# A change to a kernel

A Trainium2 kernel in Tile for eight cores. Each change is traced through the code before it is run; then its result is given, and at the end why.

## The inputs

From the reference program:

~~~python
kernel_name = 'mk_xattn_seq_d2_seqx_r4_65101f'
~~~

The reference program's inputs, by name, type and shape, before any split over the cores:

~~~text
x: bfloat16 [32, 128, 1024]
ctx_4096: bfloat16 [32, 128, 1024]
mask_Bx1x4096_ff1: bfloat16 [32, 1, 1024]
L0_xattn_W_in: bfloat16 [384, 128]
L0_xattn_b_in: bfloat16 [384]
L0_xattn_W_out: bfloat16 [128, 128]
L0_xattn_b_out: bfloat16 [128]
L1_xattn_W1: bfloat16 [6, 6]
L1_xattn_g1: bfloat16 [6]
L1_xattn_b1: bfloat16 [6]
L1_xattn_W2: bfloat16 [3, 6]
L1_xattn_g2: bfloat16 [3]
L1_xattn_b2: bfloat16 [3]
L1_xattn_W3: bfloat16 [1, 3]
L1_xattn_g3: bfloat16 [1]
L1_xattn_b3: bfloat16 [1]
~~~

## The kernel

This version passes the check below.

~~~python
import numpy as np
from concourse import mybir
DT = mybir.dt
F32, BF16, F16, U16, I32 = DT.float32, DT.bfloat16, DT.float16, DT.uint16, DT.int32
ALU = mybir.AluOpType
ACT = mybir.ActivationFunctionType
AX = mybir.AxisListType
NCORE = 8
NB = 4
C = 128
T = 1024
NT = 8
K = 30
NSEG = 32
EPS = 1e-5
TINY = 1e-20
NEG = -1e9
GROUPS = [list(range(NCORE))]
def input_shard_spec():
    ax = ("core_a", "core_b", "hbm")
    return {
        "x": (ax, None, None),
        "ctx_4096": (ax, None, None),
        "mask_Bx1x4096_ff1": (ax, None, None),
    }
def kernel(tc, ins, outs):
    nc = tc.nc
    V, S, G, PE, SY = nc.vector, nc.scalar, nc.gpsimd, nc.tensor, nc.sync
    x_d, ctx_d, mask_d = ins["x"], ins["ctx_4096"], ins["mask_Bx1x4096_ff1"]
    out_d = outs[0]
    ident_np = np.eye(128, dtype=np.float32)
    p = np.arange(128)
    u = np.arange(144)
    sel_np = np.zeros((128, 3, 144), np.float32)
    for c in range(3):
        sel_np[:, c, :] = (u[None, :] == (16 * (p // 16) + 16)[:, None]) & (p % 16 == c)[:, None]
    nege_np = np.zeros((128, 3, K), np.float32)
    for c in range(3):
        nege_np[c, c, :] = -1.0
    const_np = np.concatenate([ident_np, sel_np.reshape(128, -1), nege_np.reshape(128, -1)], axis=1)
    ident_dram = nc.inline_tensor(ident_np, name="c_ident")
    const_dram = nc.inline_tensor(const_np, name="c_const")
    with (
        tc.sbuf_pool(name="const", bufs=1) as cp,
        tc.sbuf_pool(name="keep", bufs=1) as kp,
    ):
        ip_cm = tc.sbuf_pool(name="inp", bufs=1)
        ip = ip_cm.__enter__()
        top = kp.tile([128, NB * NT, 32], F32, name="top")
        h1s = kp.tile([128, 6, NB * 240], F32, name="h1s")
        xTs = kp.tile([128, NB, 32, 128], BF16, name="xTs")
        stf = kp.tile([128, 3, NB, 6], F32, name="stf")
        crs = kp.tile([128, 3, NB], F32, name="crs")
        xn = kp.tile([128, NB, T], BF16, name="xn")
        mhalf = ip.tile([128, 128], BF16, name="mhalf")
        V.memset(mhalf[:], -0.5)
        ctxb = ip.tile([128, NB, T], BF16, name="ctxb")
        for h in range(2):
            (SY, S)[h].dma_start(out=ctxb[:, 0, h * 512:(h + 1) * 512], in_=ctx_d[0, :, h * 512:(h + 1) * 512])
        table = ip.tile([128, NB, T], BF16, name="table")
        V.memset(table[:], 0.0)
        keys = []
        for i in range(3):
            kt = ip.tile([128, T], I32, name=f"key{i}")
            G.iota(kt[:], [[1, T]], base=0, channel_multiplier=0)
            keys.append(kt)
        constb = cp.tile([128, 128 + 3 * 144 + 3 * K], BF16, name="constb")
        G.dma_start(out=constb[:], in_=const_dram[:, :])
        ident = constb[:, 0:128]
        def sel(c, n):
            o = 128 + c * 144 + 16 - n
            return constb[:, o:o + 128]
        def nege(c):
            o = 128 + 3 * 144 + c * K
            return constb[0:3, o:o + K]
        winb = ip.tile([128, 3, 128], BF16, name="winb")
        SY.dma_start(out=winb[:], in_=ins["L0_xattn_W_in"][:, :].rearrange("(a o) c -> o a c", a=3))
        woutb = ip.tile([128, 128], BF16, name="woutb")
        SY.dma_start(out=woutb[:], in_=ins["L0_xattn_W_out"][:, :])
        brow = ip.tile([1, 512], BF16, name="brow")
        SY.dma_start(out=brow[0:1, 0:384], in_=ins["L0_xattn_b_in"][:].unsqueeze(0))
        SY.dma_start(out=brow[0:1, 384:512], in_=ins["L0_xattn_b_out"][:].unsqueeze(0))
        maskrow = ip.tile([1, NB * T], BF16, name="maskrow")
        SY.dma_start(out=maskrow[:], in_=mask_d[:, :, :].rearrange("b o t -> o (b t)"))
        SY.dma_start(out=ctxb[:, 1, :], in_=ctx_d[1, :, :])
        for g in range(8):
            SY.dma_start(
                out=table[16 * g:16 * g + 3, :, :],
                in_=ctx_d[:, 0:3, :].rearrange("b c t -> c b t"),
            )
        identf = ip.tile([128, 128], F32, name="identf")
        SY.dma_start(out=identf[:], in_=ident_dram[:, :])
        prm_row = ip.tile([1, 80], BF16, name="prm_row")
        offs = {}
        o = 0
        for nm in ("W1", "g1", "b1", "W2", "g2", "b2", "W3", "g3", "b3"):
            d = ins["L1_xattn_" + nm]
            fl = d[:, :].flatten() if len(d.shape) == 2 else d[:]
            n = fl.shape[0]
            SY.dma_start(out=prm_row[0:1, o:o + n], in_=fl.unsqueeze(0))
            offs[nm] = o
            o += n
        for b in range(2, NB):
            SY.dma_start(out=ctxb[:, b, :], in_=ctx_d[b, :, :])
        ones_f = cp.tile([128, 128], F32, name="ones_f")
        V.memset(ones_f[:], 1.0 / 128.0)
        ones_b = cp.tile([1, 128], BF16, name="ones_b")
        V.memset(ones_b[:], 1.0)
        mhalf_t = cp.tile([128, 1], F32, name="mhalf_t")
        V.memset(mhalf_t[:], -0.5)
        prm = cp.tile([128, 80], F32, name="prm")
        wT = ip.tile([128, 4, 128], BF16, name="wT")
        wpad = ip.tile([128, 2, 2, 128], BF16, name="wpad")
        bcol = ip.tile([128, 5], F32, name="bcol")
        bvb = ip.tile([128, 1], BF16, name="bvb")
        bhl = ip.tile([1, 2, 128], BF16, name="bhl")
        bpad = ip.tile([1, 4, 128], BF16, name="bpad")
        e17 = ip.tile([1, 128], BF16, name="e17")
        maskcol = ip.tile([128, NB * 8], F32, name="maskcol")
        w1p = ip.tile([128, 6, 3], F32, name="w1p")
        rs = ip.tile([128, 6], F32, name="rs")
        wid1 = [ip.tile([128, 6, 128], F32 if c == 0 else F16, name=f"wid1_{c}") for c in range(3)]
        wid2 = cp.tile([128, 21, 128], BF16, name="wid2")
        V.memset(wpad[:], 0.0)
        V.memset(bpad[:], 0.0)
        V.memset(e17[:], 0.0)
        V.memset(e17[0:1, :].rearrange("p (j d) -> p j d", j=4)[:, :, 17:18], 1.0)
        bp = bpad[:].rearrange("p a (j d) -> p a j d", j=4)
        V.tensor_scalar(bp[:, 0:2, :, 0:16], brow[0:1, 0:128].rearrange("p (a j d) -> p a j d", a=2, j=4),
                        0.25, None, op0=ALU.mult)
        V.memset(bp[:, 0:2, :, 17:18], 1.0)
        V.tensor_copy(bp[:, 2:4, :, 0:16], brow[0:1, 128:256].rearrange("p (a j d) -> p a j d", a=2, j=4))
        V.memset(bp[:, 2:4, :, 16:17], 1.0)
        with tc.psum_pool(name="ps0", bufs=2) as pp0:
            pr = pp0.tile([128, 80], F32, name="pr")
            PE.matmul(pr[:, 0:o], ones_b[:], prm_row[:, 0:o], start=True, stop=True)
            V.tensor_copy(prm[:, 0:o], pr[:, 0:o])
            wt = pp0.tile([128, 4, 128], BF16, name="wt")
            for a in range(3):
                PE.transpose(wt[:, a, :], winb[:, a, :], ident)
            PE.transpose(wt[:, 3, :], woutb[:], ident)
            V.tensor_copy(wT[:], wt[:])
            for a in range(2):
                V.tensor_scalar(
                    wpad[:, a, :, :].rearrange("p g (j d) -> p g j d", j=4)[:, :, :, 0:16],
                    wT[:, a, :].rearrange("p (g j d) -> p g j d", g=2, j=4),
                    0.25 if a == 0 else 1.0, None, op0=ALU.mult)
            bc = pp0.tile([128, 512], F32, name="bc")
            for a in range(4):
                PE.matmul(bc[:, a:a + 1], bpad[0:1, a, :], ones_b[0:1, 0:1], start=True, stop=True)
            PE.matmul(bc[:, 4:5], brow[0:1, 256:384], ones_b[0:1, 0:1], start=True, stop=True)
            for i in range(NB * 8):
                PE.matmul(bc[:, 8 + i:9 + i], maskrow[0:1, i * 128:(i + 1) * 128], ones_b[0:1, 0:1],
                          start=True, stop=True)
            V.tensor_copy(bcol[:], bc[:, 0:5])
            V.tensor_copy(bvb[:], bc[:, 4:5])
            V.tensor_copy(maskcol[:], bc[:, 8:8 + NB * 8])
            bo = pp0.tile([1, 128], F32, name="bo")
            PE.matmul(bo[:], bvb[:], wT[:, 3, :], start=True, stop=False)
            PE.matmul(bo[:], ones_b[0:1, 0:1], brow[0:1, 384:512], start=False, stop=True)
            V.tensor_copy(bhl[:, 0, :], bo[:])
            V.tensor_tensor(bhl[:, 1, :], bo[:], bhl[:, 0, :], op=ALU.subtract)
        w1v = prm[:, offs["W1"]:offs["W1"] + 36].rearrange("p (j c) -> p j c", j=6)
        V.tensor_reduce(rs[:], w1v[:, :, 3:6], axis=AX.X, op=ALU.add)
        V.tensor_tensor(w1p[:], w1v[:, :, 0:3], w1v[:, :, 3:6], op=ALU.add)
        V.tensor_scalar(rs[:], rs[:], 1.0 / 3.0, None, op0=ALU.mult)
        V.tensor_tensor(w1p[:], w1p[:], rs[:].unsqueeze(2).to_broadcast([128, 6, 3]), op=ALU.subtract)
        V.tensor_scalar(w1p[:, :, 1:3], w1p[:, :, 1:3], 2.0, None, op0=ALU.mult)
        w1q = ip.tile([128, 6, 6], F32, name="w1q")
        V.tensor_tensor(w1q[:, :, 0:3], w1p[:], w1p[:], op=ALU.mult)
        for i, (c, d) in enumerate(((0, 1), (0, 2), (1, 2))):
            V.scalar_tensor_tensor(w1q[:, :, 3 + i], w1p[:, :, c], 2.0, w1p[:, :, d], op0=ALU.mult, op1=ALU.mult)
        def build_wid1():
            for c in range(3):
                for j in range(6):
                    G.tensor_scalar(wid1[c][:, j, :], identf[:], w1p[:, j, c:c + 1], None, op0=ALU.mult)
        def build_wid2():
            for i in range(18):
                G.tensor_scalar(wid2[:, i, :], ident, prm[:, offs["W2"] + i:offs["W2"] + i + 1], None, op0=ALU.mult)
            for i in range(3):
                G.tensor_scalar(wid2[:, 18 + i, :], ident, prm[:, offs["W3"] + i:offs["W3"] + i + 1], None,
                                op0=ALU.mult)
        def exchange(nm, mine, n, pool):
            every = pool.tile([128, NCORE, n], F32, name="ev_" + nm)
            with tc.collective(replica_groups=GROUPS, shared_outs=[every[:]], sems=1) as cc:
                (recv,) = cc.sems
                inc = cc.remote_dma_broadcast_einops(every[:], mine, remote_sem=recv, repeat="R p f -> S p R f")
                cc.wait_inc(recv, inc, acquire=[every[:]])
            return every
        def total(nm, every, n, pool):
            tot = pool.tile([128, n], F32, name="tot_" + nm)
            V.tensor_reduce(tot[:], every[:].rearrange("p r f -> p f r"), axis=AX.X, op=ALU.add)
            return tot
        def affine(nm, mean, e2, n, pool, goff, boff):
            var = pool.tile([128, n], F32, name="var_" + nm)
            V.tensor_tensor(var[:], mean, mean, op=ALU.mult)
            V.tensor_tensor(var[:], e2, var[:], op=ALU.subtract)
            V.tensor_scalar(var[:], var[:], 0.0, EPS, op0=ALU.max, op1=ALU.add)
            a = pool.tile([128, n], F32, name="a_" + nm)
            bb = pool.tile([128, n], F32, name="bb_" + nm)
            G.tensor_tensor(a[:], var[:], mhalf_t[:].to_broadcast([128, n]), op=ALU.pow)
            V.tensor_tensor(a[:], a[:], prm[:, goff:goff + n], op=ALU.mult)
            V.tensor_tensor(bb[:], mean, a[:], op=ALU.mult)
            V.tensor_tensor(bb[:], prm[:, boff:boff + n], bb[:], op=ALU.subtract)
            return a, bb
        def bn_coef(nm, mv, n, pool, psp, goff, boff):
            mine = pool.tile([128, 2, n], F32, name="mine_" + nm)
            V.tensor_copy(mine[:, 0, :], mv[:, :, 0])
            V.tensor_tensor(mine[:, 1, :], mv[:, :, 0], mv[:, :, 0], op=ALU.mult)
            V.tensor_tensor(mine[:, 1, :], mine[:, 1, :], mv[:, :, 1], op=ALU.add)
            ps = psp.tile([128, 2 * n], F32, name="bnp")
            PE.matmul(ps[:], ones_f[:], mine[:].rearrange("p a n -> p (a n)"), start=True, stop=True)
            snd = pool.tile([128, 2 * n], F32, name="snd_" + nm)
            V.tensor_scalar(snd[:], ps[:], 1.0 / NCORE, None, op0=ALU.mult)
            tot = total(nm, exchange(nm, snd[:], 2 * n, pool), 2 * n, pool)
            return affine(nm, tot[:, 0:n], tot[:, n:2 * n], n, pool, goff, boff)
        def bn_moments(mom, psp, tag):
            mvf = kp.tile([128, 3, 2], F32, name="mvf")
            for c in range(3):
                V.bn_aggr(mvf[:, c, :], stf[:, c])
            V.tensor_copy(mom[:, 0:3], mvf[:, :, 0])
            V.tensor_tensor(mom[:, 3:6], mvf[:, :, 0], mvf[:, :, 0], op=ALU.mult)
            V.tensor_tensor(mom[:, 3:6], mom[:, 3:6], mvf[:, :, 1], op=ALU.add)
            V.tensor_reduce(mom[:, 6:9], crs[:], axis=AX.X, op=ALU.add)
            V.tensor_scalar(mom[:, 6:9], mom[:, 6:9], 1.0 / (NB * 240), None, op0=ALU.mult)
            ps = psp.tile([128, 9], F32, name=tag)
            PE.matmul(ps[:], ones_f[:], mom[:], start=True, stop=True)
            snd = kp.tile([128, 9], F32, name="snd_1")
            V.tensor_scalar(snd[:], ps[:], 1.0 / NCORE, None, op0=ALU.mult)
            return exchange("b1", snd[:], 9, kp)
        def bn1_finish(every):
            tot = total("b1", every, 9, kp)
            pm = kp.tile([128, 6, 3], F32, name="pm1")
            pe = kp.tile([128, 6, 6], F32, name="pe1")
            mean = kp.tile([128, 6], F32, name="mean1")
            e2 = kp.tile([128, 6], F32, name="e21")
            V.tensor_tensor(pm[:], w1p[:], tot[:, 0:3].unsqueeze(1).to_broadcast([128, 6, 3]), op=ALU.mult)
            V.tensor_tensor(pe[:], w1q[:], tot[:, 3:9].unsqueeze(1).to_broadcast([128, 6, 6]), op=ALU.mult)
            V.tensor_reduce(mean[:], pm[:], axis=AX.X, op=ALU.add)
            V.tensor_reduce(e2[:], pe[:], axis=AX.X, op=ALU.add)
            return affine("b1", mean[:], e2[:], 6, kp, offs["g1"], offs["b1"])
        with (
            tc.sbuf_pool(name="w1", bufs=1) as wp1,
            tc.sbuf_pool(name="w2", bufs=2) as wp,
            tc.sbuf_pool(name="w3", bufs=3) as wp3,
            tc.psum_pool(name="psc", bufs=2) as psc,
            tc.psum_pool(name="psm", bufs=3) as psm,
            tc.psum_pool(name="psa", bufs=3) as psa,
        ):
            sqs, xbs, gts = {}, {}, {}
            wsel = wp1.tile([96, 128], BF16, name="wsel")
            V.memset(wsel[:], 0.0)
            for i in range(3):
                V.memset(wsel[32 * i:32 * i + 1, :], 1.0)
            nm = wp1.tile([128, 4, 2, 128], BF16, name="nm")
            V.memset(nm[:], 0.0)
            vas = [wp1.tile([128, 4, 8, 17], BF16, name=f"va{i}") for i in range(2)]
            for va in vas:
                V.memset(va[:, :, :, 16:17], 1.0)
            def prep(b):
                sq = wp1.tile([128, T], F32, name="sq")
                hi = wp.tile([128, T], BF16, name="sqhi")
                lo = wp.tile([128, T], BF16, name="sqlo")
                S.activation(hi[:], ctxb[:, b, :], ACT.Square)
                S.activation(sq[:], ctxb[:, b, :], ACT.Square)
                (V if b == 0 else G).tensor_tensor(lo[:], sq[:], hi[:], op=ALU.subtract)
                xb = wp.tile([128, T], BF16, name="xb")
                SY.dma_start(out=xb[:], in_=x_d[b, :, :])
                xbs[b] = xb
                if b == 0:
                    sqs[b] = [(mhalf[:], hi), (mhalf[:], lo)]
                    return
                parts = wp.tile([96, T], BF16, name="parts")
                nsq = wp1.tile([128, T], F32, name="sq")
                for h in range(2):
                    sl = slice(h * 512, (h + 1) * 512)
                    ps = psm.tile([128, 512], F32, name="m")
                    PE.matmul(ps[:], mhalf[:], hi[:, sl], start=True, stop=False)
                    PE.matmul(ps[:], mhalf[:], lo[:, sl], start=False, stop=True)
                    S.activation(parts[:, sl], ps[0:96, :], ACT.Copy)
                    S.activation(nsq[0:96, sl], ps[0:96, :], ACT.Copy)
                for i in (1, 2):
                    r = slice(0, 96 - 32 * i)
                    G.tensor_tensor(nsq[r, :], nsq[r, :], parts[r, :], op=ALU.subtract)
                    S.activation(parts[r, :], nsq[r, :], ACT.Copy)
                sqs[b] = [(wsel[:], parts)]
            def score(Ti):
                b, t = divmod(Ti, NT)
                lhs = ctxb[:, b, t * 128:(t + 1) * 128]
                pss = []
                for h in range(2):
                    ps = psc.tile([128, 512], F32, name="sc")
                    sl = slice(h * 512, (h + 1) * 512)
                    for i, (w, rows) in enumerate(sqs[b]):
                        PE.matmul(ps[:], w, rows[:, sl], start=(i == 0), stop=False)
                    PE.matmul(ps[:], lhs, ctxb[:, b, sl], start=False, stop=True)
                    pss.append(ps)
                return pss
            def make_keys(Ti, pss):
                kh = keys[Ti % 3][:].bitcast(F16)[:, 1::2]
                nb_ = wp3.tile([128, 1], F32, name="nb_")
                m8 = wp3.tile([128, 8], F32, name="m8")
                V.max(m8[:], pss[0][:, 0::4])
                V.tensor_scalar(nb_[:], m8[:, 3:4], -1.0, 2.0 ** -13, op0=ALU.mult, op1=ALU.add)
                for h in range(2):
                    S.activation(kh[:, h * 512:(h + 1) * 512], pss[h][:], ACT.Identity, bias=nb_[:])
            def select(Ti):
                kf = keys[Ti % 3][:].bitcast(F32)
                cand = wp3.tile([128, 264], F32, name="cand")
                cv = cand[:, 8:264].rearrange("p (r s) -> p r s", r=8)
                for j in range(NSEG):
                    V.max(cv[:, :, j], kf[:, j::NSEG])
                V.max(cand[:, 0:8], cand[:, 8 + 96:264])
                cur = cand[:, 0:104]
                for r in range(4):
                    tp = top[:, Ti, 8 * r:8 * r + 8]
                    V.max(tp, cur)
                    if r < 3:
                        V.match_replace(cur, tp, cur, -3.0e38)
            def gather(b, c4):
                if c4 == 0:
                    gts[b] = wp1.tile([128, 4, 960], BF16, name="gt")
                idx = wp.tile([128, 2, K], U16, name="idx")
                T0 = b * NT + 2 * c4
                G.tensor_copy(idx[:], top[:, T0:T0 + 2, :].bitcast(U16)[:, :, 0:2 * K:2])
                G.indirect_copy(
                    gts[b][:, c4, :],
                    table[:, b, :],
                    idx[:].rearrange("p a k -> p (a k)"),
                    i_know_this_is_slow=True)
            def relative(b, c, plane, p0, p1):
                gv = gts[b][:].rearrange("p c (i n) -> p c i n", n=16)
                for n in range(16):
                    PE.matmul(plane[:, p0 * 60:p1 * 60], sel(c, n), gv[:, p0:p1, :, n], start=(n == 0), stop=False)
                for t in range(2 * p0, 2 * p1):
                    PE.matmul(plane[:, t * K:(t + 1) * K], ctxb[0:3, b, t * 128:(t + 1) * 128], nege(c),
                              start=False, stop=(t == 2 * p1 - 1))
            def features(b):
                last = b == NB - 1
                f1 = lambda nm, k=1, dt=F32: wp1.tile([128, k, 240], dt, name=nm)
                xyz = f1("xyz", 3)
                sqr = f1("sqr", 3)
                def take(c, plane):
                    S.activation(sqr[:, c, :], plane, ACT.Square)
                    S.activation(xyz[:, c, :], plane, ACT.Copy)
                if last:
                    pa = psc.tile([128, 512], F32, name="sc")
                    pb_ = psc.tile([128, 512], F32, name="sc")
                    planes = [pa[:, 0:240], pa[:, 240:480], pb_[:, 0:240]]
                    for c in range(3):
                        relative(b, c, planes[c], 0, 3)
                    yield
                    for c in range(3):
                        relative(b, c, planes[c], 3, 4)
                    for c in range(3):
                        take(c, planes[c])
                else:
                    for c in range(3):
                        pl = psm.tile([128, 240], F32, name="m")
                        relative(b, c, pl[:], 0, 4)
                        take(c, pl[:])
                        if c:
                            yield
                s2 = f1("s2", 2)
                G.tensor_tensor(s2[:, 1, :], sqr[:, 0, :], sqr[:, 1, :], op=ALU.add)
                G.tensor_tensor(s2[:, 0, :], s2[:, 1, :], sqr[:, 2, :], op=ALU.add)
                sc = f1("scl", 2)
                G.tensor_scalar(sc[:], s2[:], TINY, None, op0=ALU.max)
                rt = f1("rt", 2)
                if last:
                    S.preload_act_table_set("sqrt_and_others")
                    S.activation(rt[:], sc[:], ACT.Sqrt)
                else:
                    S.preload_act_table_set("natural_log_exp_and_others")
                    S.activation(sc[:], sc[:], ACT.Ln)
                    S.activation(rt[:], sc[:], ACT.Exp, scale=0.5)
                    yield
                yz = f1("yz", 2)
                xp = f1("xp")
                V.scalar_tensor_tensor(yz[:, 0, :], s2[:, 0, :], TINY, xyz[:, 2, :], op0=ALU.is_ge, op1=ALU.mult)
                V.scalar_tensor_tensor(yz[:, 1, :], s2[:, 1, :], TINY, xyz[:, 1, :], op0=ALU.is_ge, op1=ALU.mult)
                V.scalar_tensor_tensor(xp[:, 0, :], s2[:, 1, :], TINY, xyz[:, 0, :], op0=ALU.is_ge, op1=ALU.mult)
                ax = f1("ax")
                S.activation(ax[:], xp[:], ACT.Abs)
                den = f1("sqr", 3)
                G.tensor_tensor(den[:, 0, :], rt[:, 0, :], rt[:, 1, :], op=ALU.add)
                G.tensor_tensor(den[:, 1, :], rt[:, 1, :], ax[:, 0, :], op=ALU.add)
                rd = f1("scl", 2)
                if last:
                    V.reciprocal(rd[:], den[:, 0:2, :])
                else:
                    S.activation(rd[:], den[:, 0:2, :], ACT.Ln)
                    S.activation(rd[:], rd[:], ACT.Exp, scale=-1.0)
                aa = f1("aa", 2, F16)
                (V if last else G).tensor_tensor(rd[:], yz[:], rd[:], op=ALU.mult)
                S.activation(aa[:], rd[:], ACT.Arctan)
                ge = f1("ge", 1, DT.int32)
                V.tensor_scalar(ge[:], xp[:], 0.0, None, op0=ALU.is_ge)
                hs = f1("hs")
                V.tensor_scalar(hs[:, 0, :], yz[:, 1, :], 0.0, 0.5, op0=ALU.is_ge, op1=ALU.subtract)
                if not last:
                    yield
                ph = f1("ph", 1, F16)
                V.scalar_tensor_tensor(ph[:, 0, :], hs[:, 0, :], float(np.pi), aa[:, 1, :], op0=ALU.mult,
                                       op1=ALU.subtract)
                V.copy_predicated(ph[:, 0, :], ge[:, 0, :], aa[:, 1, :])
                fp = [rt[:, 0, :], aa[:, 0, :], ph[:, 0, :]]
                for c in range(3):
                    V.bn_stats(stf[:, c, b, :], fp[c])
                for i, (c, d) in enumerate(((0, 1), (0, 2), (1, 2))):
                    V.scalar_tensor_tensor(xyz[:, i, :], fp[c], 1.0, fp[d], op0=ALU.mult, op1=ALU.mult,
                                           accum_out=crs[:, i, b:b + 1])
                if last:
                    f3.extend(fp)
                    return
                yield
                if b == 0:
                    yield
                layer1(b, fp)
            def layer1(b, fp):
                for jj in range(3):
                    hp = psm.tile([128, 2, 240], F32, name="m")
                    for j2 in range(2):
                        for c in range(3):
                            PE.matmul(hp[:, j2, :], wid1[c][:, 2 * jj + j2, :], fp[c],
                                      start=(c == 0), stop=(c == 2))
                    S.activation(h1s[:, 2 * jj:2 * jj + 2, b * 240:(b + 1) * 240], hp[:], ACT.Copy)
            def attention(b):
                zs = wp1.tile([128, T], F32, name="zs")
                zst = wp.tile([128, 2, 6], F32, name="zst")
                nrow = wp1.tile([1, T], BF16, name="nrow")
                G.tensor_scalar(nrow[:], maskrow[0:1, b * T:(b + 1) * T], 0.0, NEG, op0=ALU.is_le, op1=ALU.mult)
                for hf in range(2):
                    tok = slice(hf * 512, (hf + 1) * 512)
                    gl = slice(b * T + hf * 512, b * T + hf * 512 + 512)
                    cx = ctxb[:, b, tok]
                    qT = wp1.tile([128, 2, 512], BF16, name="qT")
                    kT = wp1.tile([128, 2, 512], BF16, name="kT")
                    q2T = wp1.tile([128, 2, 512], BF16, name="q2T")
                    for g in range(2):
                        ps = psm.tile([128, 512], F32, name="m")
                        PE.matmul(ps[:], wpad[:, 0, g, :], cx, start=True, stop=True)
                        S.activation(qT[:, g, :], ps[:], ACT.Identity, bias=bcol[:, g:g + 1])
                        ps = psm.tile([128, 512], F32, name="m")
                        PE.matmul(ps[:], wpad[:, 1, g, :], cx, start=True, stop=False)
                        PE.matmul(ps[:], e17[:], nrow[0:1, tok], start=False, stop=True)
                        S.activation(kT[:, g, :], ps[:], ACT.Identity, bias=bcol[:, 2 + g:3 + g])
                    va = vas[hf]
                    ps = psm.tile([128, 4, 128], F32, name="m")
                    for pr_ in range(4):
                        PE.matmul(ps[:, pr_, :], ctxb[:, b, hf * 512 + pr_ * 128:hf * 512 + (pr_ + 1) * 128],
                                  wT[:, 2, :], start=True, stop=True)
                    S.activation(va[:, :, :, 0:16], ps[:].rearrange("p a (h d) -> p a h d", h=8), ACT.Copy)
                    def tiles(lhs, rhs, j):
                        dst = psa.tile([128, 4, 2, 64], F32, name="att")
                        r = slice(32 * j, 32 * j + 32)
                        for pr_ in range(4):
                            for g in range(2):
                                for c2 in range(2):
                                    cs = slice(pr_ * 128 + c2 * 64, pr_ * 128 + c2 * 64 + 64)
                                    PE.matmul(dst[64 * c2:64 * c2 + 64, pr_, g, :], lhs[r, g, cs], rhs[r, g, cs],
                                              start=True, stop=True, tile_position=(32 * j, 64 * c2))
                        return dst
                    early = [tiles(qT, kT, j) for j in range(3)]
                    yield
                    for j in range(4):
                        V.tensor_reduce(nm[:, :, :, 32 * j + 16], early[j][:], axis=AX.X, op=ALU.max, negate=True)
                        if j == 0:
                            early.append(tiles(qT, kT, 3))
                    for g in range(2):
                        ps = psm.tile([128, 512], F32, name="m")
                        PE.matmul(ps[:], wpad[:, 0, g, :], cx, start=True, stop=False)
                        for pr_ in range(4):
                            PE.matmul(ps[:, pr_ * 128:(pr_ + 1) * 128], nm[:, pr_, g, :], ident,
                                      start=False, stop=(pr_ == 3))
                        S.activation(q2T[:, g, :], ps[:], ACT.Identity, bias=bcol[:, g:g + 1])
                    yield
                    pT = wp1.tile([128, 4, 4, 2, 64], BF16, name="pT")
                    for j in range(4):
                        tj = tiles(kT, q2T, j)
                        S.activation(pT[:, j], tj[:], ACT.Exp)
                    on = wp.tile([128, 4, 8, 16], BF16, name="on")
                    obs = []
                    for p2 in range(2):
                        ob = psm.tile([128, 2, 8, 17], F32, name="m")
                        for pi in range(2):
                            pr_ = 2 * p2 + pi
                            for h in range(8):
                                for c2 in range(2):
                                    r = slice(64 * c2, 64 * c2 + 64)
                                    PE.matmul(ob[r, pi, h, :], pT[r, h % 4, pr_, h // 4, :], va[r, pr_, h, :],
                                              start=True, stop=True, tile_position=(64 * c2, 64 * c2))
                        obs.append(ob)
                    yield
                    for p2 in range(2):
                        ob = obs[p2]
                        rc = wp.tile([128, 2, 8, 1], F32, name="rc")
                        V.tensor_scalar(rc[:], ob[:, :, :, 16:17], 1e-30, None, op0=ALU.max)
                        V.reciprocal(rc[:], rc[:])
                        mc = maskcol[:, b * 8 + hf * 4 + 2 * p2:b * 8 + hf * 4 + 2 * p2 + 2]
                        V.tensor_tensor(rc[:, :, :, 0], rc[:, :, :, 0], mc.unsqueeze(2).to_broadcast([128, 2, 8]),
                                        op=ALU.mult)
                        V.tensor_tensor(on[:, 2 * p2:2 * p2 + 2], ob[:, :, :, 0:16],
                                        rc[:].to_broadcast([128, 2, 8, 16]), op=ALU.mult)
                    op_ = psm.tile([128, 512], BF16, name="m")
                    for pr_ in range(4):
                        PE.transpose(op_[:, pr_ * 128:(pr_ + 1) * 128], on[:, pr_].rearrange("p h d -> p (h d)"),
                                     ident)
                    oT = wp.tile([128, 512], BF16, name="oT")
                    S.activation(oT[:], op_[:], ACT.Copy)
                    zp = psm.tile([128, 512], F32, name="m")
                    PE.matmul(zp[:], wT[:, 3, :], oT[:], start=True, stop=False)
                    PE.matmul(zp[:], bhl[0:1, 0, :], maskrow[0:1, gl], start=False, stop=False)
                    PE.matmul(zp[:], bhl[0:1, 1, :], maskrow[0:1, gl], start=False, stop=False)
                    PE.matmul(zp[:], ident, xbs[b][:, tok], start=False, stop=True)
                    S.activation(zs[:, tok], zp[:], ACT.Copy)
                    yield
                    V.bn_stats(zst[:, hf, :], zs[:, tok])
                mv = wp.tile([128, 2], F32, name="mv")
                V.bn_aggr(mv[:], zst[:])
                ve = wp.tile([128, 1], F32, name="ve")
                rstd = wp.tile([128, 1], F32, name="rstd")
                nmr = wp.tile([128, 1], F32, name="nmr")
                G.tensor_scalar(ve[:], mv[:, 1:2], EPS, None, op0=ALU.add)
                G.tensor_tensor(rstd[:], ve[:], mhalf_t[:], op=ALU.pow)
                G.tensor_tensor(nmr[:], mv[:, 0:1], rstd[:], op=ALU.mult)
                G.tensor_scalar(nmr[:], nmr[:], -1.0, None, op0=ALU.mult)
                S.activation(xn[:, b, :], zs[:], ACT.Identity, bias=nmr[:], scale=rstd[:])
                yield
                xs = wp.tile([128, 8, 128], BF16, name="xs")
                for h4 in range(2):
                    ps = psm.tile([128, 4, 128], F32, name="m")
                    for hh in range(4):
                        for q in range(4):
                            l = q * 8 + h4 * 4 + hh
                            PE.matmul(ps[32 * q:32 * q + 32, hh, :], xn[:, b, l::32], ident,
                                      start=True, stop=True, tile_position=(0, 32 * q))
                    S.activation(xs[:, h4 * 4:h4 * 4 + 4, :], ps[:], ACT.Copy)
                for q in range(4):
                    for j in range(4):
                        SY.dma_start(out=xTs[32 * j:32 * j + 32, b, q * 8:q * 8 + 8, :],
                                     in_=xs[32 * q:32 * q + 32, :, :])
            prep(0)
            make_keys(0, score(0))
            make_keys(1, score(1))
            att = []
            feat = []
            f3 = []
            for Ti in range(NB * NT):
                b, t = divmod(Ti, NT)
                if t == 0:
                    att.append(attention(b))
                pss = score(Ti + 2) if Ti + 2 < NB * NT else None
                select(Ti)
                tc.no_sync_barrier()
                if pss is not None:
                    make_keys(Ti + 2, pss)
                if t % 2 == 1:
                    gather(b, t // 2)
                if Ti == 2:
                    build_wid1()
                if Ti == 5:
                    build_wid2()
                if t == 3 and b + 1 < NB:
                    prep(b + 1)
                if Ti == NB * NT - 1:
                    break
                if Ti == NB * NT - 2:
                    fl = features(NB - 1)
                    next(fl)
                for lst in (att, feat):
                    for gen in list(lst):
                        if next(gen, "end") == "end":
                            lst.remove(gen)
                tc.no_sync_barrier()
                if t == NT - 1:
                    feat.append(features(b))
            for _ in fl:
                pass
            mom = kp.tile([128, 9], F32, name="mom")
            send1 = bn_moments(mom, psm, "m")
            for gen in att:
                for _ in gen:
                    pass
            layer1(NB - 1, f3)
            a1, c1 = bn1_finish(send1)
        ip_cm.__exit__(None, None, None)
        COLS = NB * 240
        NCOL = NB * 256
        NQ, QC = 4, 64
        with (
            tc.sbuf_pool(name="p2", bufs=1) as q1,
        ):
            attp = q1.tile([128, NCOL], BF16, name="attp")
            ki = top[:].rearrange("p t k -> p (t k)").bitcast(I32)
            codes = {}
            bds = [q1.tile([128, 128, QC], BF16, name=f"bd{i}") for i in range(3)]
            for bd in bds:
                V.memset(bd[:], 0.0)
            nbd = [0]
            def onehot_hi(b, pool):
                cb = slice(b * 256, (b + 1) * 256)
                ci = pool.tile([128, 256], I32, name="ci")
                cbf = pool.tile([128, 256], BF16, name="cbf")
                cpp = pool.tile([128, 256], BF16, name="cpp")
                ohhi = pool.tile([128, 32, 256], BF16, name="ohhi")
                V.tensor_scalar(ci[:], ki[:, cb], 5, 31, op0=ALU.logical_shift_right, op1=ALU.bitwise_and)
                V.tensor_copy(cbf[:], ci[:])
                V.transpose(cpp[:], cbf[:])
                for j in range(32):
                    V.tensor_scalar(ohhi[:, j, :], cpp[:], float(j), None, op0=ALU.is_equal)
                return ohhi
            def onehot_lo(b):
                cb = slice(b * 256, (b + 1) * 256)
                ci = q1.tile([128, 256], I32, name="ci_l")
                cbf = q1.tile([128, 256], BF16, name="cbf_l")
                cpp = q1.tile([128, 256], BF16, name="cpp_l")
                ohlo = q1.tile([128, NQ, 32, QC], BF16, name="ohlo")
                V.tensor_scalar(ci[:], ki[:, cb], 31, None, op0=ALU.bitwise_and)
                V.tensor_copy(cbf[:], ci[:])
                V.transpose(cpp[:], cbf[:])
                for j in range(32):
                    V.tensor_scalar(ohlo[:, :, j, :], cpp[:].rearrange("p (a c) -> p a c", a=NQ), float(j), None,
                                    op0=ALU.is_equal)
                return ohlo
            def spread(ohlo, qt):
                bd = bds[nbd[0] % 3]
                nbd[0] += 1
                for q in range(4):
                    r = slice(32 * q, 32 * q + 32)
                    (SY if q % 2 == 0 else G).dma_start(out=bd[r, r, :], in_=ohlo[r, qt, :, :])
                return bd
            with tc.sbuf_pool(name="mlp", bufs=1) as mp, tc.sbuf_pool(name="mlp2", bufs=2) as mp2, \
                    tc.psum_pool(name="psb", bufs=1) as pb:
                g1 = mp.tile([128, 6, COLS], BF16, name="g1")
                for j in range(6):
                    S.activation(g1[:, j, :], h1s[:, j, :], ACT.Identity, bias=c1[:, j:j + 1], scale=a1[:, j:j + 1])
                    V.scalar_tensor_tensor(g1[:, j, :], g1[:, j, :], 0.2, g1[:, j, :], op0=ALU.mult, op1=ALU.max)
                st2 = mp.tile([128, 3, 2, 6], F32, name="st2")
                h2 = [[pb.tile([128, 480], F32, name=f"h2_{i}_{s}") for s in range(2)] for i in range(3)]
                for j in range(6):
                    for i in range(3):
                        for s in range(2):
                            PE.matmul(h2[i][s][:], wid2[:, i * 6 + j, :], g1[:, j, s * 480:(s + 1) * 480],
                                      start=(j == 0), stop=(j == 5))
                            if j == 5:
                                V.bn_stats(st2[:, i, s, :], h2[i][s][:])
                mv2 = mp.tile([128, 3, 2], F32, name="mv2")
                for i in range(3):
                    V.bn_aggr(mv2[:, i, :], st2[:, i])
                a2, c2_ = bn_coef("b2", mv2, 3, mp, pb, offs["g2"], offs["b2"])
                g2 = mp.tile([128, 3, COLS], BF16, name="g2")
                for i in range(3):
                    for s in range(2):
                        gs = g2[:, i, s * 480:(s + 1) * 480]
                        S.activation(gs, h2[i][s][:], ACT.Identity, bias=c2_[:, i:i + 1], scale=a2[:, i:i + 1])
                        V.scalar_tensor_tensor(gs, gs, 0.2, gs, op0=ALU.mult, op1=ALU.max)
                st3 = mp.tile([128, 1, 2, 6], F32, name="st3")
                S.preload_act_table_set("exp_and_others")
                h3 = h2[0]
                for i in range(3):
                    for s in range(2):
                        PE.matmul(h3[s][:], wid2[:, 18 + i, :], g2[:, i, s * 480:(s + 1) * 480],
                                  start=(i == 0), stop=(i == 2))
                for s in range(2):
                    V.bn_stats(st3[:, 0, s, :], h3[s][:])
                mv3 = mp.tile([128, 1, 2], F32, name="mv3")
                V.bn_aggr(mv3[:, 0, :], st3[:, 0])
                a3, c3_ = bn_coef("b3", mv3, 1, mp, pb, offs["g3"], offs["b3"])
                for b in range(NB):
                    lg = mp2.tile([128, NT, K], F32, name="lg")
                    S.activation(lg[:], h3[b // 2][:, (b % 2) * 240:(b % 2) * 240 + 240].rearrange(
                        "p (t k) -> p t k", k=K), ACT.Identity, bias=c3_[:], scale=a3[:])
                    V.scalar_tensor_tensor(lg[:], lg[:], 0.2, lg[:], op0=ALU.mult, op1=ALU.max)
                    mx = mp2.tile([128, NT], F32, name="mx")
                    V.tensor_reduce(mx[:], lg[:], axis=AX.X, op=ALU.max)
                    V.tensor_tensor(lg[:], lg[:], mx[:].unsqueeze(2).to_broadcast([128, NT, K]), op=ALU.subtract)
                    S.activation(lg[:], lg[:], ACT.Exp)
                    sm = mp2.tile([128, NT], F32, name="sm")
                    V.tensor_reduce(sm[:], lg[:], axis=AX.X, op=ALU.add)
                    V.reciprocal(sm[:], sm[:])
                    attb = mp2.tile([128, NT, 32], BF16, name="attb")
                    G.memset(attb[:], 0.0)
                    V.tensor_tensor(attb[:, :, 0:K], lg[:], sm[:].unsqueeze(2).to_broadcast([128, NT, K]),
                                    op=ALU.mult)
                    V.transpose(attp[:, b * 256:(b + 1) * 256], attb[:].rearrange("p t k -> p (t k)"))
                codes[0] = onehot_hi(0, q1)
                ohlo = onehot_lo(0)
                bd0 = [spread(ohlo, qt) for qt in range(3)]
            hb = h1s[:].rearrange("p j c -> p (j c)").bitcast(BF16)
            at = hb[:, 0:8192].rearrange("p (l c q) -> p l c q", l=32, q=4)
            ots = [hb[:, 8192:8192 + T], hb[:, 8192 + T:8192 + 2 * T]]
            with (
                tc.sbuf_pool(name="fin", bufs=1) as fp_,
                tc.psum_pool(name="pat", bufs=4) as pat,
                tc.psum_pool(name="pag", bufs=1) as pag,
            ):
                rcvs = [fp_.tile([128, NCORE * T // 2], BF16, name=f"rcv{i}") for i in range(2)]
                every_d = nc.dram_tensor("every_dram", [NB - 1, NCORE, C, T], BF16)
                nout = [0]
                def agg(b, t0, nt):
                    cs = slice(t0 * 8, (t0 + nt) * 8)
                    xq = xn[:, b, :].rearrange("p (t q g j) -> p j t g q", t=NT, q=4, g=8)
                    ag = [pag.tile([128, 256], F32, name=f"ag{j}") for j in range(4)]
                    for l in range(32):
                        for j in range(4):
                            r = slice(32 * j, 32 * j + 32)
                            PE.matmul(ag[j][:, 0:nt * 32], xTs[r, b, l, :],
                                      at[r, l, cs, :].rearrange("p c q -> p (c q)"), start=(l == 0),
                                      stop=False, tile_position=(32 * j, 0))
                    ot = ots[nout[0] % 2]
                    nout[0] += 1
                    oq = ot[:, 0:nt * 128].rearrange("p (t q g j) -> p j t g q", t=nt, q=4, g=8)
                    for j in range(4):
                        for t in range(t0, t0 + nt):
                            PE.matmul(ag[j][:, (t - t0) * 32:(t - t0 + 1) * 32], ident, xq[:, j, t], start=False,
                                      stop=(t == t0 + nt - 1))
                        src = ag[j][:, 0:nt * 32].rearrange("p (t g q) -> p t g q", t=nt, g=8)
                        if j % 2 == 0:
                            S.activation(oq[:, j], src, ACT.Copy)
                        else:
                            V.tensor_copy(oq[:, j], src)
                    if nt == NT:
                        rcv = every_d[b, :, :, :]
                        view = rcv
                        ov = out_d[:, :, :].rearrange("(r b) c t -> b r c t", b=NB)[b]
                    else:
                        rcv = rcvs[t0 // nt][:].rearrange("p (r f) -> p r f", r=NCORE)
                        ov = out_d[:, :, :].rearrange("(r b) c t -> b c r t", b=NB)[b, :, :, t0 * 128:(t0 + nt) * 128]
                    with tc.collective(replica_groups=GROUPS, shared_outs=[rcv], sems=1) as cc:
                        (recv,) = cc.sems
                        inc = cc.remote_dma_broadcast_einops(rcv, ot[:, 0:nt * 128], remote_sem=recv,
                                                             repeat="R p f -> S p R f" if nt < NT else "R p f -> S R p f")
                        cc.wait_inc(recv, inc, acquire=[rcv])
                    SY.dma_start(out=ov, in_=rcv)
                for b in range(NB):
                    ohhi = codes[b] if b == 0 else onehot_hi(b, q1 if b % 2 == 0 else fp_)
                    if b > 0:
                        ohlo = onehot_lo(b)
                    cb = slice(b * 256, (b + 1) * 256)
                    V.tensor_tensor(ohhi[:], ohhi[:],
                                    attp[:, cb].unsqueeze(1).to_broadcast([128, 32, 256]), op=ALU.mult)
                    for qt in range(NQ):
                        bd = bd0[qt] if b == 0 and qt < 3 else spread(ohlo, qt)
                        for i in range(4):
                            ps = pat.tile([128, 4, 4, 32], F32, name="atp")
                            for cc_ in range(16):
                                c, j = i * 16 + cc_, cc_ % 4
                                PE.matmul(ps[32 * j:32 * j + 32, cc_ // 4, :, :].rearrange("p q l -> p (q l)"),
                                          ohhi[:, :, qt * QC + c], bd[:, :, c], start=True, stop=True,
                                          tile_position=(0, 32 * j))
                            c0 = qt * (QC // 4) + i * 4
                            dst = at[:, :, c0:c0 + 4, :].rearrange("p l c q -> p c q l")
                            if i % 4 != 3:
                                S.activation(dst, ps[:], ACT.Copy)
                            else:
                                V.tensor_copy(dst, ps[:])
                        if b == NB - 1 and qt % 2 == 1:
                            agg(b, qt // 2 * 4, 4)
                    if b < NB - 1:
                        agg(b, 0, NT)
~~~

## The check

Each version is built for the chip and then run in the instruction-level simulator with its race detector on. The run must end, and the outputs must be finite and agree with the reference within bounds. A version can fail by a data race, a semaphore race, a deadlock, NaN or inf, wrong values, a read of memory that it has not written, or a refusal by the build. The simulator fills memory that was never written with NaN and refuses most reads of bytes that still belong to an earlier tile. Tile gives a tile its slot at its first write; tiles of one tag take their slots in the order in which the code first writes them, while other ready work may be reordered; a deadlock over slots is found when the kernel is built. The race detector takes semaphore waits and drains, with what follows from them, as order. Queue order serves between TensorE's matmuls and transposes, except in the row-tile case below; on another engine it does not order a compute instruction's write after an earlier compute instruction's read, whatever the distance. It also counts as data races, when nothing orders them, two engines on one PSUM bank and 32-partition quadrant, reads included; two matmuls from different row tiles of one tiling mode into one bank and quadrant; and two Pool instructions in which different Q7 cores both read or both write the same 16 partitions, the cores being counted from each operand's start partition. A wait on an engine's compute instruction covers its earlier compute instructions. Most reads of SBUF or PSUM bytes last written under another tensor's name are refused, padding included.

## Change 1, to the kernel above

~~~diff
--- before.py
+++ after.py
@@ -243,9 +243,9 @@
             tc.sbuf_pool(name="w1", bufs=1) as wp1,
             tc.sbuf_pool(name="w2", bufs=2) as wp,
             tc.sbuf_pool(name="w3", bufs=3) as wp3,
-            tc.psum_pool(name="psc", bufs=2) as psc,
-            tc.psum_pool(name="psm", bufs=3) as psm,
-            tc.psum_pool(name="psa", bufs=3) as psa,
+            tc.psum_pool(name="psc", bufs=4) as psc,
+            tc.psum_pool(name="psm", bufs=2) as psm,
+            tc.psum_pool(name="psa", bufs=2) as psa,
         ):
             sqs, xbs, gts = {}, {}, {}
             wsel = wp1.tile([96, 128], BF16, name="wsel")
@@ -461,12 +461,12 @@
                                     PE.matmul(dst[64 * c2:64 * c2 + 64, pr_, g, :], lhs[r, g, cs], rhs[r, g, cs],
                                               start=True, stop=True, tile_position=(32 * j, 64 * c2))
                         return dst
-                    early = [tiles(qT, kT, j) for j in range(3)]
+                    early = [tiles(qT, kT, j) for j in range(2)]
                     yield
                     for j in range(4):
                         V.tensor_reduce(nm[:, :, :, 32 * j + 16], early[j][:], axis=AX.X, op=ALU.max, negate=True)
-                        if j == 0:
-                            early.append(tiles(qT, kT, 3))
+                        if j < 2:
+                            early.append(tiles(qT, kT, j + 2))
                     for g in range(2):
                         ps = psm.tile([128, 512], F32, name="m")
                         PE.matmul(ps[:], wpad[:, 0, g, :], cx, start=True, stop=False)
@@ -543,6 +543,7 @@
             prep(0)
             make_keys(0, score(0))
             make_keys(1, score(1))
+            ready = {2: score(2)}
             att = []
             feat = []
             f3 = []
@@ -550,18 +551,19 @@
                 b, t = divmod(Ti, NT)
                 if t == 0:
                     att.append(attention(b))
-                pss = score(Ti + 2) if Ti + 2 < NB * NT else None
+                if Ti + 3 < NB * NT:
+                    ready[Ti + 3] = score(Ti + 3)
                 select(Ti)
                 tc.no_sync_barrier()
-                if pss is not None:
-                    make_keys(Ti + 2, pss)
+                if Ti + 2 in ready:
+                    make_keys(Ti + 2, ready.pop(Ti + 2))
                 if t % 2 == 1:
                     gather(b, t // 2)
                 if Ti == 2:
                     build_wid1()
                 if Ti == 5:
                     build_wid2()
-                if t == 3 and b + 1 < NB:
+                if t == 2 and b + 1 < NB:
                     prep(b + 1)
                 if Ti == NB * NT - 1:
                     break
~~~

### Trace

1. The hunks in order.
 - Pools: `psc` goes from 2 to 4 slots (tag "sc"), `psm` from 3 to 2 (tag "m"), `psa` from 3 to 2 (tag "att").
 - Attention: `early` starts with two tiles, and the tiles for j=2 and j=3 are made inside the reduce loop.
 - Prologue: `ready = {2: score(2)}` is added.
 - Main loop: the score runs at Ti+3 and the keys at Ti+2, through `ready`.
 - `prep(b + 1)` moves from t == 3 to t == 2.

2. PSUM space. Each "sc", "m" and "att" tile takes one 2 KiB bank: 512 fp32, or 4*2*64 = 512 fp32, and `op_` is smaller. The sum is 4+2+2 = 8 banks, the whole of PSUM. `pp0` closed earlier, so the space fits exactly.

3. Do four "sc" slots carry the longer lead? The prologue makes score(0) and consumes it, then score(1) and consumes it, then score(2) stays live with two tiles. Ti=0 makes score(3), so four are live, and `make_keys(2, ...)` frees two. Ti=15 makes score(18) while score(17) is held: four again. Ti=28 makes score(31). Ti=29 only pops it. At Ti=30 `features(3)` takes `pa` and `pb_` with nothing else live. The slots are enough.

4. Does each score find its inputs? `score(8)` is now issued at Ti=5 and needs `sqs[1]`, which `prep(1)` sets at Ti=2. Ti=13 needs `sqs[2]`, set at Ti=10. Ti=21 needs `sqs[3]`, set at Ti=18. No lookup is missing, and `parts` is written under its own name first.

5. Key buffers: `make_keys(Ti+2)` still writes `keys[(Ti+2)%3]`, and `select(Ti)` reads `keys[Ti%3]`. The rotation is unchanged. Only the matmuls into PSUM moved earlier.

6. Do two "att" slots suffice? Two tiles live over the first yield. At j=0 the reduce of `early[0]` precedes tile 2, and at j=1 the reduce of `early[1]` precedes tile 3. Thus each new tile has a freed slot whose reader is earlier in the code. `early[2]` exists by j=2 and `early[3]` by j=3. The four `tj` tiles are each read by an Exp at once. No other code uses "att" between these yields. This closes.

7. Which "m" tiles live over a yield? In attention nearly all are read by an activation in the same stage. The exception is `obs`: `ob = psm.tile([128, 2, 8, 17], F32, name="m")` twice, `obs.append(ob)`, then `yield`. The readers, `V.tensor_scalar(rc[:], ob[:, :, :, 16:17], ...)` and the multiply, come in the next stage. With two slots, the `obs` pair fills the tag. Any "m" tile first written between those two stages needs a slot that only the next stage frees.

8. When are the `obs` held? The attention of b is stepped once per Ti from t=0: step 1 early, step 2 q2T, step 3 obs, step 4 zs, step 5 early of hf=1, step 6 q2T, step 7 obs, step 8 zs. The pair is held from the step at t=2 to the step at t=3, and from t=6 to t=7.

9. Users near t=2: `prep(b+1)` runs before the generators at t=2, so it finds both slots free. At the old t=3 it would have met the held pair. `features(b-1)` at t=2 is at its third step, which does Ln and Exp with no PSUM tile. Its `pl` tiles belong to t=0 (c=0 and c=1) and t=1 (c=2). Nothing asks for "m" in this window.

10. Users near t=6: does `layer1` fall there? For b=0, `features(0)` is appended at the end of Ti=7 and is first stepped at Ti=8. Its yields are after c=1 (Ti=8), after c=2 (Ti=9), after the Exp (Ti=10), after `hs` (Ti=11), after the cross sums (Ti=12), and the additional `if b == 0: yield` (Ti=13). The seventh step, at Ti=14, runs `layer1(0, fp)`. Ti=14 is b=1, t=6.

11. In Ti=14 the loop `for lst in (att, feat)` steps attention first. That is step 7 of attention(1), which writes both `ob` tiles. Then `layer1` does `hp = psm.tile([128, 2, 240], F32, name="m")` and writes it with matmuls, three times. Both slots belong to `obs`. With three slots the third served all three `hp` tiles in turn.

12. Can the readers of `obs` run ahead of `hp`? They are coded in the attention step of Ti=15. Between stand `tc.no_sync_barrier()` at the end of Ti=14 and the one after `select(15)`. By its use, this barrier keeps the work coded after it behind the work coded before it in the schedule. `hp` must be placed before the barrier and needs an `ob` release, while the releasing reads lie behind the barrier. Neither can be placed, which is a cycle over slots. If the barrier bound each engine's queue alone, the Vector reads would depend on nothing behind `hp` and could proceed. So the cycle rests on the barrier spanning engines. The Trainium skill does not say.

13. Other features: for b=1 and b=2 there is one yield fewer, so `layer1` runs at t=5, after the step 6 activations have freed both slots. Only b=0 collides.

14. The tail: attention(3) has done step 7 at Ti=30, and Ti=31 breaks before the generators. `bn_moments(mom, psm, "m")` therefore also asks for an "m" slot while the `obs` pair is held. No barrier stands between that and the remaining attention steps, so reordering could serve it, but it is a second tight place and it now leans on reordering.

15. Races: the new score order keeps matmuls and their readers on tiles whose waits Tile generates, and no two live tiles share a bank. No unwritten read was found.

16. Weighing. Space, the "sc" and "att" counts and the moved `prep` all close. The fault met first is at Ti=14: `layer1(0)` wants a third "m" tile between the writing of `obs` and their reads beyond a scheduling barrier. The forecast is a deadlock over slots, found when the kernel is built. The remaining doubt is the reach of the barrier.

Verdict before the run: it deadlocks (chance of passing: 13 in 100).

### Result

The version deadlocked.

~~~text
concourse.bass_interp.DeadlockException: Deadlock detected!
Tile m_2533 (needed by I-2534, InstMatmult from kernel.py::425) is waiting for a slot of tag 'm' (without tag= or offset=, a tile's tag is its name) of pool 'psm' (bufs=2); all of that tag's slots are held by m_2467, m_2500.
If the tiles on a line above must be live at the same time, raise bufs= for their tag or give some of them another tag.
Core 0, ins I-2535, InstMatmult from kernel.py::425 deadlocked waiting for instruction I-2534, InstMatmult from kernel.py::425 to start in instruction I-2535
Core 0, ins I-2536, InstMatmult from kernel.py::425 deadlocked waiting for instruction I-2535, InstMatmult from kernel.py::425 to start in instruction I-2536
Core 0, ins I-2540, InstActivation from kernel.py::427 deadlocked waiting for instruction I-2539, InstMatmult from kernel.py::425 to complete in instruction I-2540
Core 0, ins I-2540, InstActivation from kernel.py::427 deadlocked waiting for instruction I-2536, InstMatmult from kernel.py::425 to complete in instruction I-2540
Core 0, ins I-2542, InstMatmult from kernel.py::425 deadlocked waiting for instruction I-2534, InstMatmult from /opt
~~~

## Trying a fix

Steps 11 and 12 found this: `m_2533`, needed by `I-2534`, is the first `hp` of `layer1(0, fp)`; `m_2467` and `m_2500` are the `obs` pair, with `bufs=2`. A repair must run `layer1(0)` outside the pair's span; step 14's tail tile needs another pool.

~~~diff
--- before.py
+++ after.py
@@ -415,6 +415,4 @@
                     return
                 yield
-                if b == 0:
-                    yield
                 layer1(b, fp)
             def layer1(b, fp):
@@ -581,5 +579,5 @@
                 pass
             mom = kp.tile([128, 9], F32, name="mom")
-            send1 = bn_moments(mom, psm, "m")
+            send1 = bn_moments(mom, psc, "sc")
             for gen in att:
                 for _ in gen:
~~~

Without the extra yield, `layer1(0)` runs at Ti=13, t=5, after the `q2T` activations, as it does for b=1 and b=2. The tail moments take an "sc" slot: only `pa` and `pb_` were in use, of four, and the eight banks stay eight. The operands of `layer1(0)` are complete by Ti=12. The remaining risk is a further fault that the deadlock hid, in the moved `prep` or the reordered scores; the recounts make it small. Chance of passing: 85 in 100.

The patched version passed the check.

The run confirms that no deadlock is left and that nothing hidden behind it fails the check; the patched version was not run on a chip. The patch cures the fault by calling `layer1(0)` while no `obs` pair is held. It gives up that batch's extra step of delay and keeps the change's longer score lead. The paragraph before the patch says that the tail tile "needs another pool"; no run tested the patch without the hunk to `psc`, so that need is not proven. It also says that a repair must run `layer1(0)` outside the pair's span, which is too strict: a slot of another tag that is free at that point could serve `hp` too. No run tried that.

## Why change 1 failed

A tile whose tag has no free slot waits until an earlier tile of that tag gives up its slot; the message shows this wait and names the two holders. Before the change the third "m" slot protected these lines: it served each `hp` in turn while the `obs` pair waited for its reads. That `tc.no_sync_barrier()` kept those reads behind `hp` is likely, as the message does not name it.

On a chip. The build stops while the instructions are being ordered, so no program exists and nothing reaches a chip.

The trace in hindsight. The forecast was right, by the right cause. Steps 8, 10 and 11 decided it, on the yield counts, and they hold. Step 12 left open whether the reads could run ahead of `hp`. The result shows that they did not. Step 14's tight place, the moments tile against a held `obs` pair, was not reached by the failing version. The patched version takes that tile from "sc", so whether reordering would have served it in "m" stays open.

To carry over. When a change lowers the slots of a shared tag, list the tiles of that tag held across a generator's yield and count every other request made before their reads, trip by trip. Include a stage that one batch runs a trip later, and any scheduling barrier between the request and the reads.
